# A change to a kernel

A Trainium2 kernel in raw Bass. Each change is traced through the code before it is run; then its result is given, and at the end why.

## The inputs

From the reference program:

~~~python
kernel_name = 'mk_seq_preln_d1_jaxref_r8_59a9e0'
~~~

The reference program's inputs, by name, type and shape:

~~~text
L0_attn_hidden_states: float32 [16, 512, 128]
L0_attn_Wq: float32 [128, 128]
L0_attn_Wk: float32 [128, 128]
L0_attn_Wv: float32 [128, 128]
L0_attn_Wg: float32 [128, 128]
L0_attn_Wo: float32 [128, 128]
L0_attn_lepe_w: float32 [128, 1, 5]
L0_attn_lepe_b: float32 [128]
L0_ffn_gate_w: float32 [8, 128]
L0_ffn_w1: float32 [8, 128, 512]
L0_ffn_b1: float32 [8, 512]
L0_ffn_w2: float32 [8, 512, 128]
L0_ffn_b2: float32 [8, 128]
~~~

## The kernel

This version passes the check below. Parts that the changes do not touch are left out, as marked.

~~~python
from contextlib import ExitStack
import numpy as np
import concourse.bass as bass
from concourse import mybir
ALU = mybir.AluOpType
ACT = mybir.ActivationFunctionType
F32 = mybir.dt.float32
F32R = mybir.dt.float32r
BF16 = mybir.dt.bfloat16
U32 = mybir.dt.uint32
AX_X = mybir.AxisListType.X
P = 128
NB = 16
S = 512
SUB = S // P
N_TOK = NB * S
D = 128
H = 8
DK = D // H
TAPS = 5
PAD = TAPS // 2
E = 8
TOP_K = 2
F = 512
FC = F // P
EPS = 1e-5
ND = D + H
TS = 512
TSUB = TS // P
CAP = N_TOK + TS
N_TILES = (TOP_K * N_TOK + E * (TS - 1)) // TS
ROW = D + E
WPACK = 2 * F
BPACK = FC + 1 + E
WBLOCK = 2 * WPACK + BPACK
NBUF = 3
N_GROUPS = N_TILES // NBUF
DOWN_LAG = 2
ADD_LAG = 5
N_H = DOWN_LAG + 1
N_XT = 2
LEAD = 2
N_YROW = 5
LOW_ROW = 32
MORE_GOT = 4
N_GOT = N_YROW + MORE_GOT
CASTS_FROM = 1
CASTS_TO = 7
LAST_PLAIN = 8
N_FIRST = 4
N_EARLY = E + 1
EARLY_FROM = -(-(E * (TS - 1) + (N_EARLY - 1) * TS + 1) // (TOP_K * S))
EARLY_AT = EARLY_FROM + 4
TAILS_AT, TAILS_IN, TABLE_AT = 4, 3, N_EARLY - 1
PAIR = NB - 2
ROUNDS = N_TOK // TS
RE = ROUNDS * E
REGION = CAP // TS
DUMP = E * REGION
CUMS = 2 * N_TILES + 2
KEYS = CUMS + NB * E
UNTIL = KEYS + RE
OUT_ROWS = (DUMP + 4) * TS
N_CLEAR = 28
CLEAR = OUT_ROWS // P * D // N_CLEAR
N_PROJ = 5
FIRST = {"ident": P}
WPROJ = {"w_proj": N_PROJ * D}
SECOND = {"lepe_rows": TAPS * D, "cos_t": S, "sin_t": S, "head_mask": ND, "before": P}
LATE = {"w_o": D, "lepe_b": 1, "gate_t": E, "expert_no": E, "region": SUB * E}
TABLE = {"entry_e": E, "entry_from": 1, "entry_val": 2, "entry_no": 1, "entry_row": RE, "tile_no": N_TILES,
         "ring_no": N_TILES, "dump_row": N_TILES}
X_GROUPS = ((0, 1), (1, 2), (2, 4), (4, 8), (8, 12), (12, 16))
def build(nc, x, first, w_proj, second, late, tables_k, table, w_experts, b_experts, out):
    rows_in = nc.dram_tensor("rows_in", ((DUMP + NBUF) * TS, ROW), F32, kind="Internal").ap()
    rows_out = nc.dram_tensor("rows_out", (OUT_ROWS, D), F32, kind="Internal").ap()
    with ExitStack() as ctx:
        def sb(name, shape, dt=F32):
            return ctx.enter_context(nc.sbuf_tensor(name, shape, dt))
        def bank(name, n=1):
            return ctx.enter_context(nc.psum_tensor(name, [P, n * 512], F32))
        def sem(name):
            return ctx.enter_context(nc.semaphore(name))
        def part(whole, widths, name):
            names = list(widths)
            at = sum(widths[n] for n in names[:names.index(name)])
            return whole[:, at:at + widths[name]]
# ... lines 88 to 121 left out
        nb = [sb(f"nb{i}", [P, 2 * SUB]) for i in range(2)]
        lgs = sb("lgs", [P, 2 * SUB, E])
        lg = sb("lg", [P, 2 * SUB, E])
        ex = sb("ex", [P, 2 * SUB, E])
# ... lines 126 to 128 left out
        oh16 = sb("oh16", [P, 2 * SUB, E], BF16)
        top8 = sb("top8", [P, 2 * SUB, E])
        top_at = sb("top_at", [P, 2 * SUB, E], U32)
        tmp16 = sb("tmp16", [P, TOP_K, 2 * SUB, E])
        red = sb("red", [P, 2 * SUB])
# ... lines 134 to 164 left out
        def sa(name, shape, dt=F32):
            return attention.enter_context(nc.sbuf_tensor(name, shape, dt))
# ... lines 167 to 215 left out
        def w_part(block, n, low):
            return block[:, low * WPACK + n * P:low * WPACK + (n + 1) * P]
        def b_part(block, at, n):
            return block[:, 2 * WPACK + at:2 * WPACK + at + n].bitcast(F32)
        qp = bank("qp", 2)
        kvp = bank("kvp", 2)
        KV, CV, GW, XB = [bank(n) for n in ("kv", "conv", "gate_wo", "rows")]
        HB, YB, TY, XT = [qp[:, 0:512], qp[:, 512:1024], kvp[:, 0:512]], [kvp[:, 512:1024], KV[:]], GW, CV
        names = """first_in wproj_in late_in second_in tabk_in table_in wraw_in0 wraw_in1 bres_in x_in0 x_in1 x_in2 x_in3 x_in4 x_in5
            consts_set ends_clear ones_set wsplit w_high w_low bef_set
            st1_ready st2_ready mv1_ready mv2_ready ve_ready ln_log ln_rs nb_ready xn_ready xnT_psum xnTh_ready xnTl_ready
            q_psum qp_psum q_sin q_rot kvp_psum k_sin ktok_ready vtok_ready conv_psum g_psum g_saved
            kv_psum vs_psum v_row v_low v_ends ks_masked num_psum rden_ready att_ready a_tr o_ready
            wo_psum x2_ready yn_ready w_kept y_tr yT_ready gate_psum lgs_ready
            lg_sub ex_ready rt oh_ready rank_psum rk_read slots_ready scat0 scat1 scat2 scat3 scat4
            tail_set early_read touch_e pos_e key_psum_e cum_psum_e pick_e table_psum_e table_e cum_psum fill_ready tails_in dummy_in tb diag_ready touch_psum pick_ready table_psum table_ready need_ready
            xg_in0 xg_in1 xg_in2 wst_in0 wst_in1 wst_in2 x_tr xTh_ready xTl_ready wsel_ready wv_ready
            h_psum h_silu h_high h_cast h_low y_psum yT_saved yo_tr yo_ready stored0 stored1 stored2
# ... lines 234 to 236 left out
        def after(eng, name, n, alone=False):
            if n <= 0:
                return
            eng.wait_ge(s[name], n)
            if alone:
                eng.nop(nofuse=True)
        block = ctx.enter_context(nc.Block())
        def cast_early(n):
            return CASTS_FROM * FC <= n < CASTS_TO * FC and n % 2 == 0
        def early_casts(n):
            return len([k for k in range(n) if cast_early(k)])
        def hbank(t, c):
            return HB[(t * FC + c) % len(HB)]
        def on(i, lag):
            return 0 <= i - lag < NB
        def halved_in(i):
            return [e for e in range(E) if (e // 2 if e < E - 2 else e - E // 2 + 1) == i]
        def has_ln(i):
            return on(i, -2) or on(i, 2)
        def all_of(n):
            return min(n, NB)
        def real(t):
            return 0 <= t < N_TILES
        def tiles_until(b):
            return min(max(TOP_K * (b + 1) + E - 1, N_EARLY + E), N_TILES)
# ... lines 262 to 264 left out
        def added(t):
            return add_at.index(t) if t in add_at else None
        def plain(b):
            return b >= NB - LAST_PLAIN
        def fills(n, ring):
            return n // ring + 1
        def x_arrived(eng, b):
            for g, (lo, hi) in enumerate(X_GROUPS):
                if lo == b:
                    after(eng, f"x_in{g}", 16, alone=True)
        def ranks_of(f):
            if f == PAIR - 1:
                return KV[:, 3 * D:3 * D + SUB * E]
            return XB[:, max(f - PAIR, 0) * SUB * E:(max(f - PAIR, 0) + 1) * SUB * E]
        def routed(b):
            return slice(max(b - PAIR, 0) * SUB, (max(b - PAIR, 0) + 1) * SUB)
        def rows_of(b):
            return yrow[b % N_YROW]
        def rows_free(eng, b):
            after(eng, f"scat{b % N_YROW}", b // N_YROW * (SUB * TOP_K * 16), alone=True)
        xv = x.rearrange("(b j p) d -> p (b j) d", p=P, j=SUB)
        ov = out.rearrange("(b j p) d -> p (b j) d", p=P, j=SUB)
        def batch(v, b, n=1):
            return v[:, b * SUB:(b + n) * SUB, :]
        @block.sync
        def _(sp):
            def load_x(g):
                lo, hi = X_GROUPS[g]
                sp.dma_start(batch(xres, lo, hi - lo), batch(xv, lo, hi - lo)).then_inc(s[f"x_in{g}"], 16)
# ... lines 294 to 300 left out
            def load_expert(e):
                after(sp, "w_low", e - 1)
                sp.dma_start(wraw[e % 2][:], w_experts[e]).then_inc(s[f"wraw_in{e % 2}"], 16)
# ... lines 304 to 319 left out
            def clear(n):
                sp.dma_start(pieces[:, n * CLEAR:(n + 1) * CLEAR].rearrange("p (n w) -> p n w", w=TSUB * D),
                             zeros.unsqueeze(1).to_broadcast([P, CLEAR // (TSUB * D), TSUB * D])).then_inc(s["clear_in"], 16)
# ... lines 323 to 325 left out
            def fill_end(e):
                r = sp.value_load(fill_at[0:1, e:e + 1], min_val=e * CAP, max_val=e * CAP + N_TOK)
                sp.dma_start(rows_in[bass.ds(r, TS), :].rearrange("(p j) w -> p j w", p=P), tail[:]).then_inc(s["tails_in"], 16)
            def scattered(n):
                for r in range(N_YROW):
                    sp.wait_ge(s[f"scat{r}"], fills(n - 1 - r, N_YROW) * (SUB * TOP_K * 16))
            rows_at = {}
            def load_rows(t):
                r = sp.value_load((trow_e if t < N_EARLY else trow)[0:1, t:t + 1], min_val=0, max_val=DUMP * TS + (NBUF - 1) * TS)
                rows_at[t] = r
                after(sp, "x_tr", t - NBUF + 1)
                after(sp, "wv_ready", t - NBUF + 1)
                sp.dma_start(xg[t % NBUF][:], rows_in[bass.ds(r, TS), :].rearrange("(p j) w -> p j w", p=P)
                             ).then_inc(s[f"xg_in{t % NBUF}"], 16)
            def load_weights(t):
                e = sp.value_load((texp_e if t < N_EARLY else texp)[0:1, t:t + 1], min_val=0, max_val=E - 1)
                after(sp, "yT_saved", t - NBUF + 1)
                sp.dma_start(wst[t % NBUF][:].bitcast(F32),
                             wres[:, bass.ds(e, 1), :].rearrange("p a w -> p (a w)").bitcast(F32)
                             ).then_inc(s[f"wst_in{t % NBUF}"], 16)
            def store_rows(t):
                after(sp, "yo_ready", t + 1)
                sp.dma_start(rows_out[bass.ds(rows_at[t], TS), :].rearrange("(p j) w -> p j w", p=P), yo[t % NBUF][:]
                             ).then_inc(s[f"stored{t % NBUF}"], 16)
            sp.wait_ge(s["w_low"], E)
            sp.wait_ge(s["bres_in"], 16)
            sp.wait_ge(s["clear_in"], N_CLEAR * 16)
            sp.wait_ge(s["table_e"], 2)
            scattered(EARLY_FROM)
            for name in ("conv_psum", "k_sin", "vtok_ready", "ks_masked", "q_rot"):
                sp.wait_ge(s[name], NB)
            load_weights(0)
            load_rows(0)
            def leave(b):
                after(sp, "combined", b + 1)
                sp.dma_start(batch(ov, b), batch(xres, b)).then_inc(s["out_in"], 16)
# ... lines 362 to 364 left out
                    store_rows(t - NBUF)
                    sp.wait_ge(s["table_ready"], 2)
                    sp.wait_ge(s["tails_in"], E * 16)
                    sp.wait_ge(s["dummy_in"], NBUF * 16)
                    scattered(NB)
                    load_rows(t + 1)
                else:
                    if real(t + 1):
                        load_rows(t + 1)
                    if real(t) and t > 0:
                        load_weights(t)
                    if real(t - NBUF):
                        store_rows(t - NBUF)
                if t == TAILS_AT:
                    sp.wait_ge(s["fill_ready"], 1)
                if TAILS_AT <= t < TAILS_AT + TAILS_IN:
                    for e in range((t - TAILS_AT) * E // TAILS_IN, (t - TAILS_AT + 1) * E // TAILS_IN):
                        fill_end(e)
                if added(t - 2) is not None:
                    leave(added(t - 2))
            for k in range(NBUF):
                sp.wait_ge(s[f"stored{k}"], N_GROUPS * 16)
            sp.wait_ge(s["out_in"], NB * 16)
        @block.tensor
        def _(pe):
            def transposes(dst, src, name):
                for j in range(SUB):
                    last = nc.tensor.transpose(dst[:, j * P:(j + 1) * P], src(j), idn)
                last.then_inc(s[name], 1)
            def product(dst, w_h, w_l, r_h, r_l, first, last, done=None):
                nc.tensor.matmul(dst, w_h, r_h, start=first, stop=False)
                nc.tensor.matmul(dst, w_l, r_h, start=False, stop=False)
                third = nc.tensor.matmul(dst, w_h, r_l, start=False, stop=last)
                if done:
                    third.then_inc(s[done], 1)
                return third
            def project(dst, n, par, name):
                product(dst, wproj_h[:, n, :], wproj_l[:, n, :], xnT_h[par][:, PAD:PAD + S], xnT_l[par][:, PAD:PAD + S],
                        True, True).then_inc(s[name], 1)
            def keys_values(par, subtiles):
                for j in subtiles:
                    rows = slice(PAD + j * P, PAD + (j + 1) * P)
                    dst = kvp[:, 2 * j * D:2 * (j + 1) * D]
                    nc.tensor.matmul(dst, xnT_h[par][:, rows], wproj_h[:, 3:5, :], start=True, stop=False)
                    nc.tensor.matmul(dst, xnT_h[par][:, rows], wproj_l[:, 3:5, :], start=False, stop=False)
                    last = nc.tensor.matmul(dst, xnT_l[par][:, rows], wproj_h[:, 3:5, :], start=False, stop=True)
                return last
            def rank(f):
                after(pe, "oh_ready", f + 1)
                after(pe, "rt", PAIR * RT_STEPS + 9 if f > PAIR else 0)
                if f == PAIR - 1:
                    after(pe, "ks_masked", NB)
                    after(pe, "table_e", 2)
                else:
                    after(pe, "xnTl_ready", all_of(f + 5))
                    after(pe, "lgs_ready", all_of(f + 1) if f < PAIR else NB)
                at = routed(f).start
                dst = ranks_of(f).rearrange("p (j e) -> p j e", j=SUB)
                nc.tensor.matmul(dst, bef16[:], oh16[:, at:at + SUB, :], start=True, stop=True)
                if f > 0:
                    nc.tensor.matmul(dst, one16[:], cum16[:, f - 1:f, :].to_broadcast([P, SUB, E]), start=False, stop=True,
                                     skip_group_check=True)
                for k in range(SUB - 1):
                    last = nc.tensor.matmul(dst[:, k + 1:SUB], one16[:], oh16[:, at + k:at + k + 1, :].to_broadcast([P, SUB - 1 - k, E]),
                                            start=False, stop=True, skip_group_check=True)
                last.then_inc(s["rank_psum"], 1)
            def leave_attention(d):
                after(pe, "o_ready", d + 1)
                after(pe, "g_saved", all_of(d + 2))
                for j in range(SUB):
                    last = nc.tensor.matmul(GW[:, j * D:(j + 1) * D], oT[:, j * P:(j + 1) * P], wo,
                                            start=True, stop=True)
                last.then_inc(s["wo_psum"], 1)
            def rows_to_gate(e):
                after(pe, "yn_ready", e + 1)
                after(pe, "xnTl_ready", all_of(e + 4))
                after(pe, "rk_read", min(e, PAIR - 1))
                after(pe, "lgs_ready", e)
                transposes(XB, lambda j: rows_of(e)[:, j, 0:D], "y_tr")
            def gate(e):
                after(pe, "yT_ready", e + 1)
                for j in range(SUB):
                    last = nc.tensor.matmul(XB[:, j * E:(j + 1) * E], yT[:, j * P:(j + 1) * P], gateT,
                                            start=True, stop=True)
                last.then_inc(s["gate_psum"], 1)
            early = KV[:, 2 * D:2 * D + RE]
            def early_table(i):
                if i == EARLY_AT:
                    after(pe, "rt", (EARLY_FROM - 1) * RT_STEPS + 9)
                    nc.tensor.matmul(early[:, 0:EARLY_FROM * E], one16[:], cum16[:, 0:EARLY_FROM, :].rearrange("p b e -> p (b e)"),
                                     start=True, stop=True).then_inc(s["cum_psum_e"], 1)
                if i == EARLY_AT + 1:
                    pe.wait_ge(s["early_read"], 1)
                if i == EARLY_AT + 2:
                    pe.wait_ge(s["touch_e"], 1)
                    nc.tensor.matmul(early, one16[:], diag16[:], start=True, stop=True).then_inc(s["key_psum_e"], 1)
                if i == EARLY_AT + 3:
                    pe.wait_ge(s["early_read"], 2)
                    pe.wait_ge(s["pick_e"], 1)
                    nc.tensor.matmul(early[0:1, 0:N_EARLY], val16[:, 0:1], pick16[:, 0:N_EARLY], start=True, stop=True)
                    nc.tensor.matmul(early[0:1, N_EARLY:2 * N_EARLY], val16[:, 1:2], pick16[:, 0:N_EARLY], start=True, stop=True
                                     ).then_inc(s["table_psum_e"], 1)
                if i == EARLY_AT + 4:
                    pe.wait_ge(s["table_e"], 2)
            pe.wait_ge(s["first_in"], 16)
            pe.wait_ge(s["wproj_in"], 16)
            pe.wait_ge(s["ones_set"], 1)
            def step(i, par):
                b, c, o = i, i - 1, 1 - par
                if on(i, 1):
                    after(pe, "vtok_ready", c + 1)
                    nc.tensor.matmul(kvp[:, 0:D], xsum[o][:].to_broadcast([P, P]), wproj[:, 4, :], start=True, stop=True).then_inc(s["vs_psum"], 1)
                    after(pe, "ktok_ready", c + 1)
                    after(pe, "ks_masked", c)
                    early_table(i)
                    for j in range(SUB):
                        last = nc.tensor.matmul(KV[:, 0:D + 1], ktok[:, j, :], vtok[:, j, :],
                                                start=(j == 0), stop=(j == SUB - 1))
                    last.then_inc(s["kv_psum"], 1)
                if on(i, 0):
                    after(pe, "xnTl_ready", b + 1)
                    after(pe, "att_ready", b - 1)
                    if i == 0:
                        pe.wait_ge(s["wsplit"], 2)
                    project(qp[:, 0:512], 0, par, "q_psum")
                    project(qp[:, 512:1024], 1, par, "qp_psum")
                if on(i, 4):
                    rank(i - 4)
                if on(i, 2):
                    leave_attention(i - 2)
                if on(i, 0):
                    after(pe, "v_low", b)
                    keys_values(par, range(2))
                if on(i, 1):
                    after(pe, "ks_masked", c + 1)
                    after(pe, "v_ends", 1)
                    after(pe, "v_row", c + 1)
                    after(pe, "q_rot", c + 1)
                    if on(i, 0):
                        after(pe, "q_sin", b + 1)
                    after(pe, "v_low", c + 1)
                    for n in range(2):
                        both = qp[:, n * 512:n * 512 + 2 * ND]
                        nc.tensor.matmul(both, ends_r[:], vrow[:].unsqueeze(1).to_broadcast([P, 2, ND]), start=True, stop=True)
                        for j in range(2 * n, 2 * n + 2):
                            at = n * 512 + j % 2 * ND
                            last = nc.tensor.matmul(qp[:, at:at + ND], qrot[o][:, j * P:(j + 1) * P], kvbd[:],
                                                    start=False, stop=True, skip_group_check=True)
                    last.then_inc(s["num_psum"], 1)
                if on(i, 3):
                    rows_to_gate(i - 3)
                if on(i, 0):
                    keys_values(par, range(2, SUB)).then_inc(s["kvp_psum"], 1)
                if on(i, 3):
                    gate(i - 3)
                if on(i, 1):
                    after(pe, "att_ready", c + 1)
                    for j in range(SUB):
                        last = nc.tensor.matmul(CV[:, j * P:(j + 1) * P], att[:, j, :], idn, start=False, stop=True,
                                                is_transpose=True, skip_group_check=True)
                    last.then_inc(s["a_tr"], 1)
                if on(i, 0):
                    if on(i, 2):
                        after(pe, "x2_ready", i - 1)
                    project(GW[:], 2, par, "g_psum")
                if on(i, -1):
                    after(pe, "xn_ready", i + 2)
                    after(pe, "xnTl_ready", i + 1)
                    if on(i, 3):
                        after(pe, "lgs_ready", i - 2)
                    transposes(XB, lambda j: xn[:, j, :], "xnT_psum")
                if on(i, 0):
                    after(pe, "o_ready", b)
                    if i == 0:
                        pe.wait_ge(s["late_in"], 16)
                        pe.wait_ge(s["second_in"], 16)
                        pe.wait_ge(s["wsplit"], 5)
                        pe.wait_ge(s["bef_set"], 1)
                    for t in range(TAPS):
                        product(CV[:], wconv_h[:, t, :], wconv_l[:, t, :], xnT_h[par][:, t:t + S], xnT_l[par][:, t:t + S],
                                t == 0, t == TAPS - 1, "conv_psum" if t == TAPS - 1 else None)
            for i in range(-LEAD, NB + 1):
                step(i, i % 2)
            def drain(t, c):
                if (t, c) == (0, 1):
                    rows_to_gate(NB - 1)
                if (t, c) == (0, 2):
                    gate(NB - 1)
                if (t, c) == (1, 3):
                    after(pe, "lgs_ready", NB)
                    after(pe, "rt", PAIR * RT_STEPS + 10)
                    nc.tensor.matmul(XB[:, CUMS:CUMS + NB * E], one16[:], cum16[:].rearrange("p b e -> p (b e)"), start=True, stop=True
                                     ).then_inc(s["cum_psum"], 1)
                    rank(NB - 2)
                    rank(NB - 1)
                if (t, c) == (3, 2):
                    pe.wait_ge(s["rk_read"], NB)
                    pe.wait_ge(s["diag_ready"], 1)
                    nc.tensor.matmul(XB[:, KEYS:KEYS + RE], one16[:], diag16[:], start=True, stop=True)
                    nc.tensor.matmul(XB[:, UNTIL:UNTIL + NB], one16[:], rest16[:], start=True, stop=True
                                     ).then_inc(s["touch_psum"], 1)
                if (t, c) == (4, 2):
                    pe.wait_ge(s["pick_ready"], 1)
                    nc.tensor.matmul(XB[0:1, 0:N_TILES], val16[:, 0:1], pick16[:], start=True, stop=True)
                    nc.tensor.matmul(XB[0:1, N_TILES:2 * N_TILES], val16[:, 1:2], pick16[:], start=True, stop=True
                                     ).then_inc(s["table_psum"], 1)
            def rows_to_features(t):
                after(pe, f"xg_in{t % NBUF}", fills(t, NBUF) * 16)
                after(pe, "xTl_ready", t)
                transposes(XT, lambda j: xg[t % NBUF][:, j, 0:D], "x_tr")
            def up(t, c):
                n = t * FC + c
                w = wst[t % NBUF]
                if c == 0:
                    after(pe, f"wst_in{t % NBUF}", fills(t, NBUF) * 16)
                    after(pe, "xTl_ready", t + 1)
                after(pe, "h_silu", n - len(HB) + 1)
                product(hbank(t, c), w_part(w, c, 0), w_part(w, c, 1),
                        xT_h[t % N_XT][:], xT_l[t % N_XT][:], True, True).then_inc(s["h_psum"], 1)
# ... lines 584 to 592 left out
            def features_to_rows(t):
                after(pe, "yT_saved", t + 1)
                after(pe, "yo_ready", t)
                after(pe, "x2_ready", NB)
                transposes(TY, lambda j: yTs[:, j * P:(j + 1) * P], "yo_tr")
# ... lines 598 to 617 left out
        def _(act):
# ... lines 619 to 622 left out
            def split_high(e):
                after(act, f"wraw_in{e % 2}", (e // 2 + 1) * 16)
                nc.scalar.copy(wres[:, e, 0:WPACK], wraw[e % 2][:]).then_inc(s["w_high"], 1)
            def apply(dst, x_batch, at, o, done):
                for j in range(SUB):
                    last = nc.scalar.activation(dst[:, j, 0:D], xres[:, x_batch * SUB + j, :], ACT.Identity,
                                                bias=nb[o][:, at + j:at + j + 1], scale=rs[o][:, at + j:at + j + 1])
                last.then_inc(s[done], 1)
            def spreads(i):
                after(act, "ve_ready", i + 3)
                after(act, "ln_rs", i + 2)
                nc.scalar.activation(ln_ve[:], ve[:], ACT.Ln).then_inc(s["ln_log"], 1)
                after(act, "ln_log", i + 3)
                after(act, "xn_ready", all_of(i + 1))
                after(act, "yn_ready", i - 3)
                nc.scalar.activation(rs[i % 2][:], ln_ve[:], ACT.Exp, scale=-0.5).then_inc(s["ln_rs"], 1)
            def rows_normal(e):
                o = e % 2
                after(act, "nb_ready", e + 5, alone=True)
                rows_free(act, e)
                apply(rows_of(e), e, SUB, o, "yn_ready")
            def save_rows(e):
                after(act, "y_tr", e + 1)
                after(act, "gate_psum", e)
                nc.scalar.copy(yT[:], XB[:]).then_inc(s["yT_ready"], 1)
            def save_logits(e):
                after(act, "gate_psum", e + 1)
                after(act, "rt", (min(e, PAIR) - 1) * RT_STEPS + 2 if e > 0 else 0)
                nc.scalar.copy(lgs[:, routed(e)], XB[:, 0:SUB * E].rearrange("p (j e) -> p j e", j=SUB)).then_inc(s["lgs_ready"], 1)
            def exponents(e, n=1):
                after(act, "lg_sub", e + n)
                nc.scalar.activation(ex[:, 0:n * SUB], lg[:, 0:n * SUB], ACT.Exp).then_inc(s["ex_ready"], n)
# ... lines 655 to 698 left out
            def drain(t, c):
                if (t, c) == (0, 1):
                    save_rows(NB - 1)
                if (t, c) == (0, 2):
                    save_logits(NB - 1)
                if (t, c) == (0, 3):
                    exponents(PAIR, 2)
            def x_high(t):
                after(act, "x_tr", t + 1)
                after(act, "h_psum", (t - N_XT + 1) * FC)
                nc.scalar.copy(xT_h[t % N_XT][:], XT[:]).then_inc(s["xTh_ready"], 1)
            def weigh(t):
                after(act, "wv_ready", t + 1)
                after(act, f"stored{t % NBUF}", t // NBUF * 16, alone=True)
                after(act, "yo_tr", t + 1)
                for j in range(TSUB):
                    last = nc.scalar.activation(yo[t % NBUF][:, j, :], TY[:, j * D:(j + 1) * D], ACT.Copy,
                                                scale=wv[t % NBUF][:, j:j + 1])
                last.then_inc(s["yo_ready"], 1)
# ... lines 718 to 802 left out
                def second(j):
                    nc.gpsimd.indirect_dma_start(
                        got[b % N_GOT][:, j, :], None, rows_out,
                        bass.IndirectOffsetOnAxis(ap=slots[:, b, 1, j:j + 1], axis=0)).then_inc(s[f"got1_{b % N_GOT}"], 16)
# ... lines 807 to 810 left out
                        after(pool, "combined", b - N_FIRST + 1, alone=True)
                    for j in range(SUB):
                        nc.gpsimd.indirect_dma_start(
                            first_got[b % N_FIRST][:, j, :], None, rows_out,
                            bass.IndirectOffsetOnAxis(ap=slots[:, b, 0, j:j + 1], axis=0)).then_inc(s[f"got0_{b % N_GOT}"], 16)
                    return
                for j in range(SUB):
                    second(j)
                    nc.gpsimd.indirect_dma_start(
                        xres[:, b * SUB + j, :], None, rows_out,
                        bass.IndirectOffsetOnAxis(ap=slots[:, b, 0, j:j + 1], axis=0),
                        compute_op=ALU.add).then_inc(s[f"got0_{b % N_GOT}"], 16)
            pool.wait_ge(s["need_ready"], 1)
            for b in range(NB):
                gather(b)
        @block.vector
        def _(dve):
            for i in range(2):
                nc.vector.memset(xnT_h[i][:].bitcast(F32), 0.0)
                nc.vector.memset(xnT_l[i][:].bitcast(F32), 0.0)
            for i in range(2):
                nc.vector.memset(mv[i][:], 0.0)
            nc.vector.memset(pos[:], 0.0).then_inc(s["consts_set"], 1)
            dve.wait_ge(s["consts_set"], 2)
            dve.wait_ge(s["ones_set"], 1)
            nc.vector.tensor_copy(ends_r[:], ends[:])
            nc.vector.tensor_copy(vrow[:, D:ND], v_end[:]).then_inc(s["v_ends"], 1)
            def statistic(i, par, n):
                second, j = n // SUB % 2 == 0, n % SUB
                at = SUB + j if second else j
                if not on(i, 2 if second else -2):
                    return
                count = i - 1 if second else i + 3
                st_sem, mv_sem = ("st2_ready", "mv2_ready") if second else ("st1_ready", "mv1_ready")
                if n < 2 * SUB:
                    if j == 0:
                        after(dve, mv_sem, count - 1, alone=True)
                        if second:
                            after(dve, "x2_ready", count, alone=True)
                        else:
                            x_arrived(dve, count - 1)
                    last = nc.vector.bn_stats(st[:, at, :], xres[:, (count - 1) * SUB + j, :])
                    if j == SUB - 1:
                        last.then_inc(s[st_sem], 1)
                else:
                    if j == 0:
                        after(dve, st_sem, count, alone=True)
                        after(dve, "nb_ready", i + 1, alone=True)
                    last = nc.vector.bn_aggr(mv[par][:, at, :], st[:, at, :])
                    if j == SUB - 1:
                        last.then_inc(s[mv_sem], 1)
            def variances(i, par):
                after(dve, "mv1_ready", min(i + 3, NB))
                after(dve, "mv2_ready", i - 1)
                after(dve, "ln_rs", i + 2)
                nc.vector.tensor_scalar(ve[:], mv[par][:, :, 1], EPS, None, ALU.add).then_inc(s["ve_ready"], 1)
            def low_tokens(i, o):
                if on(i, -1):
                    after(dve, "xnTh_ready", i + 2)
                    after(dve, "conv_psum", i)
                    nc.vector.tensor_tensor(xnT_l[o][:, PAD:PAD + S], XB[:], xnT_h[o][:, PAD:PAD + S].bitcast(F32),
                                            ALU.subtract).then_inc(s["xnTl_ready"], 1)
            def bc(ap, n):
                return ap[:, 0:n * SUB].unsqueeze(2).to_broadcast([P, n * SUB, E])
            def by_batch(ap, n):
                return ap.rearrange("p (n j) e -> p n j e", n=n)
            def each(table, n):
                return table.unsqueeze(1).to_broadcast([P, n, SUB, E])
            def chain(n, i=NB, par=0):
                done = [n]
                def link(ins, between=None):
                    done[0] = done[0] + 1
                    ins.then_inc(s["rt"], 1)
                    if between is not None and i < NB:
                        if between < 4 * SUB:
                            statistic(i, par, between)
                        else:
                            early_piece(i, between - 4 * SUB)
                    after(dve, "rt", done[0])
                return link
            def top_values(b, i=NB, par=0, n=1):
                link, w = chain(b * RT_STEPS, i, par), slice(0, n * SUB)
                after(dve, "lgs_ready", b + n)
                for j in range(n * SUB):
                    last = nc.vector.max(top8[:, j, :], lgs[:, j, :])
                link(last, 5)
                after(dve, "ex_ready", b)
                nc.vector.tensor_tensor(lg[:, w], lgs[:, w], top8[:, w, 0:1].to_broadcast([P, n * SUB, E]), ALU.subtract
                                        ).then_inc(s["lg_sub"], n)
                for j in range(n * SUB):
                    last = nc.vector.max_index(top_at[:, j, :], top8[:, j, :], lgs[:, j, :])
                link(last, 6)
            def one_hots(link, at, n):
                w, wide = slice(0, n * SUB), [P, TOP_K, n * SUB, E]
                link(nc.vector.tensor_tensor(oh[:, :, w], expert_no.unsqueeze(1).unsqueeze(1).to_broadcast(wide),
                                             top_at[:, w, 0:TOP_K].rearrange("p j k -> p k j").unsqueeze(3).to_broadcast(wide),
                                             ALU.is_equal), at)
            def normalise(b, link, i, par, n):
                w = slice(0, n * SUB)
                after(dve, "ex_ready", b + n)
                link(nc.vector.tensor_reduce(red[:, w], ex[:, w], AX_X, ALU.add), 13)
                link(nc.vector.reciprocal(red[:, w], red[:, w]), 14)
                low_tokens(i, 1 - par)
                link(nc.vector.tensor_tensor(pr[:, w], ex[:, w], bc(red, n), ALU.mult), 15)
            def keep(b, link, i, par, at, n):
                w = slice(0, n * SUB)
                link(nc.vector.tensor_tensor(ohs[:, w], oh[:, 0, w], oh[:, 1, w], ALU.add), at)
                if has_ln(i) and i < NB:
                    variances(i, par)
                after(dve, "rank_psum", b)
                nc.vector.tensor_copy(oh16[:, w], ohs[:, w]).then_inc(s["oh_ready"], n)
                for k in range(n):
                    rows_free(dve, b + k)
                    nc.vector.tensor_tensor(rows_of(b + k)[:, :, D:D + E], ohs[:, k * SUB:(k + 1) * SUB],
                                            pr[:, k * SUB:(k + 1) * SUB], ALU.mult).then_inc(s["w_kept"], 1)
                link(nc.vector.tensor_reduce(msum[:, 0:n], ohs[:, w].rearrange("p (n j) e -> p n e j", n=n), AX_X, ALU.add), at + 1)
                for k in range(n):
                    if b + k == 0:
                        link(nc.vector.tensor_copy(cum16[:, 0, :], msum[:, 0]))
                    else:
                        link(nc.vector.tensor_tensor(cum16[:, b + k, :], cum16[:, b + k - 1, :], msum[:, k], ALU.add), at + 2)
            def choose(b, i, par):
                top_values(b, i, par)
                if i < NB:
                    for k in range(7, 12):
                        statistic(i, par, k)
                link = chain(b * RT_STEPS + 2, i, par)
                one_hots(link, 12, 1)
                normalise(b, link, i, par, 1)
                keep(b, link, i, par, 16, 1)
                if i < NB:
                    for k in range(3, 5):
                        early_piece(i, k)
            def place(b, n=1):
                link, w = chain(b * RT_STEPS + 8 + n), slice(0, n * SUB)
                after(dve, "rank_psum", b + n)
                ranks = ranks_of(b) if n == 1 else XB[:, 0:n * SUB * E]
                nc.vector.tensor_tensor(by_batch(rk[:, w], n), ranks.rearrange("p (n j e) -> p n j e", n=n, j=SUB), each(reg0, n),
                                        ALU.add).then_inc(s["rk_read"], n)
                after(dve, "rk_read", b + n)
                link(nc.vector.tensor_tensor(tmp16[:, :, w], oh[:, :, w], rk[:, w].unsqueeze(1).to_broadcast([P, TOP_K, n * SUB, E]),
                                             ALU.mult))
                link(nc.vector.tensor_reduce(slot_f[:, :, w], tmp16[:, :, w], AX_X, ALU.add))
                nc.vector.tensor_copy(slots[:, b:b + n].rearrange("p n k j -> p k n j"),
                                      slot_f[:, :, w].rearrange("p k (n j) -> p k n j", n=n)).then_inc(s["slots_ready"], n)
            def shifts(i):
                o = 1 - i % 2
                after(dve, "ln_rs", i + 2)
                after(dve, "xn_ready", all_of(i))
                after(dve, "yn_ready", i - 4)
                nc.vector.scalar_tensor_tensor(nb[o][:], mv[o][:, :, 0], -1.0, rs[o][:], ALU.mult,
                                               ALU.mult).then_inc(s["nb_ready"], 1)
            def residual(d):
                after(dve, "wo_psum", d + 1)
                nc.vector.tensor_tensor(batch(xres, d), GW[:].rearrange("p (j d) -> p j d", j=SUB), batch(xres, d),
                                        ALU.add).then_inc(s["x2_ready"], 1)
            def split_low(e):
                after(dve, "w_high", e + 1)
                nc.vector.tensor_tensor(wres[:, e, WPACK:2 * WPACK], wraw[e % 2][:], wres[:, e, 0:WPACK].bitcast(F32),
                                        ALU.subtract).then_inc(s["w_low"], 1)
            def split_projections():
                dve.wait_ge(s["first_in"], 16)
                dve.wait_ge(s["wproj_in"], 16)
                nc.vector.tensor_copy(wproj_h[:], wproj).then_inc(s["wsplit"], 1)
                dve.wait_ge(s["wsplit"], 1)
                nc.vector.tensor_tensor(wproj_l[:], wproj, wproj_h[:].bitcast(F32), ALU.subtract).then_inc(s["wsplit"], 1)
            def split_convolution():
                dve.wait_ge(s["second_in"], 16)
                dve.wait_ge(s["late_in"], 16)
                nc.vector.tensor_tensor(wconv[:], lrows, wproj[:, 4:5, :].to_broadcast([P, TAPS, D]),
                                        ALU.mult).then_inc(s["wsplit"], 1)
                nc.vector.tensor_copy(bef16[:], bef).then_inc(s["bef_set"], 1)
                dve.wait_ge(s["wsplit"], 3)
                nc.vector.tensor_copy(wconv_h[:], wconv[:]).then_inc(s["wsplit"], 1)
                dve.wait_ge(s["wsplit"], 4)
                nc.vector.tensor_tensor(wconv_l[:], wconv[:], wconv_h[:].bitcast(F32), ALU.subtract).then_inc(s["wsplit"], 1)
                dve.wait_ge(s["tabk_in"], 16)
            def step(i, par):
                b, c, d, o = i, i - 1, i - 2, 1 - par
                if i == -1:
                    split_projections()
                if i == 0:
                    split_convolution()
                if on(i, 1):
                    after(dve, "kv_psum", c + 1)
                    after(dve, "num_psum", c)
                    nc.vector.tensor_tensor(kvbd[:, 0:D], KV[:, 0:D], hmask[:, 0:D], ALU.mult)
                    nc.vector.tensor_scalar(kvbd[:, D:ND], hmask[:, D:ND], KV[:, D:D + 1], None,
                                            ALU.mult).then_inc(s["ks_masked"], 1)
                    after(dve, "v_row", c + 1)
                    low = slice(LOW_ROW, LOW_ROW + 1)
                    nc.vector.tensor_tensor(vrow[low, 0:D], kvp[low, 0:D], vrow[low, 0:D].bitcast(F32),
                                            ALU.subtract).then_inc(s["v_low"], 1)
                    early_read(i)
                if on(i, 0):
                    after(dve, "q_psum", b + 1)
                    after(dve, "q_rot", b)
                    nc.vector.tensor_tensor(q_c[:], qp[:, 0:512], cosT, ALU.mult)
                    if on(i, 4):
                        place(i - 4)
                    if has_ln(i - 1):
                        shifts(i)
                    after(dve, "qp_psum", b + 1)
                    nc.vector.tensor_tensor(q_s[:], qp[:, 512:1024], sinT, ALU.mult).then_inc(s["q_sin"], 1)
                if has_ln(i - 1) and not on(i, 0):
                    shifts(i)
                if on(i, 4) and not on(i, 0):
                    place(i - 4)
                if on(i, 2):
                    residual(d)
                hurry = i >= NB
                if not hurry:
                    for n in range(SUB + 1):
                        statistic(i, par, n)
                if on(i, 1):
                    after(dve, "num_psum", c + 1)
                    v = qp[:].rearrange("p (n m) -> p n m", n=2)[:, :, 0:2 * ND].rearrange("p n (j m) -> p n j m", j=2)
                    nc.vector.reciprocal(rden[:].rearrange("p (n j) h -> p n j h", n=2), v[:, :, :, D:ND]
                                         ).then_inc(s["rden_ready"], 1)
                    after(dve, "rden_ready", c + 1)
                    after(dve, "a_tr", c)
                    for n in range(2):
                        last = nc.vector.tensor_tensor(
                            att[:, 2 * n:2 * n + 2, :].rearrange("p j (h e) -> p j h e", h=H),
                            v[:, n, :, 0:D].rearrange("p j (h e) -> p j h e", h=H),
                            rden[:, 2 * n:2 * n + 2, :].unsqueeze(3).to_broadcast([P, 2, H, DK]), ALU.mult)
                    last.then_inc(s["att_ready"], 1)
                if hurry:
                    for n in range(4 * SUB):
                        statistic(i, par, n)
                    if has_ln(i):
                        variances(i, par)
                if on(i, 0):
                    after(dve, "kvp_psum", b + 1)
                    after(dve, "ktok_ready", b)
                    k = kvp[:].rearrange("p (j c) -> p j c", j=SUB)[:, :, 0:D]
                    nc.vector.tensor_tensor(k_c[:], k, tabk[:, 0], ALU.mult)
                    def halves(v, t):
                        return v.rearrange("p j (h t e) -> p j h t e", h=H, t=2)[:, :, :, t, :]
                    for t in range(2):
                        last_k = nc.vector.tensor_tensor(halves(k_s[:], t), halves(k, 1 - t), halves(tabk[:, 1], t), ALU.mult)
                    last_k.then_inc(s["k_sin"], 1)
                if on(i, 1):
                    after(dve, "a_tr", c + 1)
                    after(dve, "wo_psum", c)
                    nc.vector.scalar_tensor_tensor(oT[:], CV[:], lb, gT[o][:], ALU.add,
                                                   ALU.mult).then_inc(s["o_ready"], 1)
                if i == NB:
                    shifts(i + 1)
                if on(i, 3):
                    choose(i - 3, i, par)
                else:
                    for n in range(SUB + 1, 4 * SUB):
                        statistic(i, par, n)
                    low_tokens(i, o)
                    if has_ln(i) and not hurry:
                        variances(i, par)
                for e in halved_in(i):
                    split_low(e)
            tb = [0]
            def link(ins):
                tb[0] += 1
                ins.then_inc(s["tb"], 1)
                dve.wait_ge(s["tb"], tb[0])
            early = KV[:, 2 * D:2 * D + RE]
            def counts(sums, n):
                link(nc.vector.tensor_tensor(cum_sel[:, 0:n, :], sums, entry_e.unsqueeze(1).to_broadcast([P, n, E]), ALU.mult))
                link(nc.vector.tensor_reduce(cum[:, 0:n], cum_sel[:, 0:n, :], AX_X, ALU.add))
                link(nc.vector.tensor_scalar(touched16[:, 0:n], cum[:, 0:n], entry_from, None, ALU.is_gt))
                link(nc.vector.tensor_reduce(n_touched[:], touched16[:, 0:n], AX_X, ALU.add))
            def order(keys):
                link(nc.vector.scalar_tensor_tensor(key_row[:], keys, float(RE), entry_row, ALU.mult, ALU.subtract))
                link(nc.vector.tensor_scalar(ahead[:], key_row[:], key[:], None, ALU.is_gt))
                link(nc.vector.tensor_reduce(pos[:], ahead[:], AX_X, ALU.add))
            def early_read(i):
                if i == EARLY_AT:
                    dve.wait_ge(s["cum_psum_e"], 1)
                    nc.vector.tensor_tensor(cum_sel[:, 0:EARLY_FROM, :], early[:, 0:EARLY_FROM * E].rearrange("p (b e) -> p b e", b=EARLY_FROM),
                                            entry_e.unsqueeze(1).to_broadcast([P, EARLY_FROM, E]), ALU.mult).then_inc(s["early_read"], 1)
                if i == EARLY_AT + 2:
                    dve.wait_ge(s["key_psum_e"], 1)
                    nc.vector.scalar_tensor_tensor(key_row[:], early, float(RE), entry_row, ALU.mult, ALU.subtract
                                                   ).then_inc(s["early_read"], 1)
                if i == EARLY_AT + 3:
                    dve.wait_ge(s["table_psum_e"], 1)
                    nc.vector.tensor_scalar(trow_e[:], early[0:1, 0:N_EARLY], float(DUMP), float(TS), ALU.add, ALU.mult
                                            ).then_inc(s["table_e"], 1)
                    nc.vector.tensor_copy(texp_e[:], early[0:1, N_EARLY:2 * N_EARLY]).then_inc(s["table_e"], 1)
            def early_piece(i, k):
                def piece(ins):
                    tb[0] += 1
                    ins.then_inc(s["tb"], 1)
                at, n = (i - EARLY_AT, k), EARLY_FROM
                if k < {-1: 1, 0: 5, 1: 2, 2: 5, 3: 1}.get(at[0], 0):
                    after(dve, "tb", tb[0])
                if at == (-1, 0):
                    dve.wait_ge(s["table_in"], 16)
                    nc.vector.tensor_copy(val16[:], entry_val)
                if at == (0, 0):
                    dve.wait_ge(s["early_read"], 1)
                    piece(nc.vector.tensor_reduce(cum[:, 0:n], cum_sel[:, 0:n, :], AX_X, ALU.add))
                if at == (0, 1):
# ... lines 1113 to 1123 left out
                if at == (2, 0):
                    dve.wait_ge(s["early_read"], 2)
                    piece(nc.vector.tensor_scalar(ahead[:], key_row[:], key[:], None, ALU.is_gt))
                if at == (2, 1):
# ... lines 1128 to 1137 left out
            def table_counts():
                dve.wait_ge(s["cum_psum"], 1)
                sums = XB[:, CUMS:CUMS + NB * E].rearrange("p (b e) -> p b e", b=NB)
                nc.vector.tensor_tensor(fill_at[:], sums[0:1, NB - 1, :], reg0[0:1, 0, :], ALU.add).then_inc(s["fill_ready"], 1)
                counts(sums, NB)
            def table_keys():
                nc.vector.tensor_scalar(valid[:], n_touched[:], 1.0, None, ALU.min)
                nc.vector.tensor_scalar(rest16[:], touched16[:], rest[:], None, ALU.mult)
                link(nc.vector.scalar_tensor_tensor(n_touched[:], sel[:], float(2 * NB), n_touched[:], ALU.mult, ALU.add))
                nc.vector.scalar_tensor_tensor(key[:], n_touched[:], float(RE), entry_no, ALU.mult, ALU.subtract)
                nc.vector.tensor_scalar(diag16[:], idn, n_touched[:], None, ALU.mult).then_inc(s["diag_ready"], 1)
            def table_order():
                dve.wait_ge(s["touch_psum"], 1)
                order(XB[:, KEYS:KEYS + RE])
                nc.vector.tensor_scalar(pick16[:], tile_no, pos[:], valid[:], ALU.is_equal, ALU.mult).then_inc(s["pick_ready"], 1)
            def table_needs():
                until = XB[0:1, UNTIL:UNTIL + NB]
                link(nc.vector.tensor_tensor(need_g[:], ring_no[0:1].unsqueeze(1).to_broadcast([1, NB, NBUF, N_GROUPS]),
                                             until.unsqueeze(2).unsqueeze(3).to_broadcast([1, NB, NBUF, N_GROUPS]), ALU.is_lt))
                link(nc.vector.tensor_reduce(need_s[:], need_g[:], AX_X, ALU.add))
                nc.vector.tensor_scalar(need_u[:], need_s[:], 16.0, 16.0, ALU.mult, ALU.max).then_inc(s["need_ready"], 1)
            def table_rows():
                dve.wait_ge(s["table_psum"], 1)
                link(nc.vector.tensor_scalar(trow_f[:], XB[0:1, 0:N_TILES], float(DUMP), float(TS), ALU.add, ALU.mult))
                nc.vector.tensor_copy(texp[:], XB[0:1, N_TILES:2 * N_TILES]).then_inc(s["table_ready"], 1)
                link(nc.vector.scalar_tensor_tensor(tdump[:], trow_f[:], float(DUMP * TS), dump_row[0:1, :], ALU.is_equal, ALU.mult))
                nc.vector.tensor_tensor(trow[:], trow_f[:], tdump[:], ALU.add).then_inc(s["table_ready"], 1)
# ... lines 1165 to 1192 left out
            def x_low(t):
                after(dve, "xTh_ready", t + 1)
                nc.vector.tensor_tensor(xT_l[t % N_XT][:], XT[:], xT_h[t % N_XT][:].bitcast(F32),
                                        ALU.subtract).then_inc(s["xTl_ready"], 1)
# ... lines 1197 to 1239 left out
RT_STEPS = 11
LAST_STEP = N_TILES + ADD_LAG + 4
_INS = ["x", "first", "w_proj", "second", "late", "tables_k", "table", "w_experts", "b_experts"]
def rope_tables():
    inv = (np.float32(1.0) / np.float32(10000.0) ** (np.arange(0, DK, 2, dtype=np.float32) / np.float32(DK))).astype(np.float32)
    freqs = np.arange(S, dtype=np.float32)[:, None] * inv[None, :]
    emb = np.concatenate([freqs, freqs], axis=1)
    sign = np.where(np.arange(DK) < DK // 2, -1.0, 1.0).astype(np.float32)
    cos = np.tile(np.cos(emb).astype(np.float32), (1, H))
    sin = np.tile(np.sin(emb).astype(np.float32) * sign[None, :], (1, H))
    return cos, sin
def head_masks():
    head = np.arange(D) // DK
    full = (head[:, None] == head[None, :]).astype(np.float32)
    each = (head[:, None] == np.arange(H)[None, :]).astype(np.float32)
    return np.concatenate([full, each], axis=1) * np.float32(DK ** -0.5)
def constants():
# ... lines 1257 to 1261 left out
    return {
# ... lines 1263 to 1265 left out
        "region": np.tile(experts * CAP, (P, SUB)),
# ... lines 1267 to 1276 left out
def kernel(**inputs):
# ... lines 1278 to 1303 left out
    for name in _INS:
        a = np.ascontiguousarray(lay[name])
        arrays[f"in_{name}"] = a
        args.append(nc.dram_tensor(f"in_{name}", a.shape, mybir.dt.from_np(a.dtype), kind="ExternalInput").ap())
    args.append(nc.dram_tensor("out_x", (N_TOK, D), F32, kind="ExternalOutput").ap())
# ... lines 1309 to 1312 left out
~~~

## The check

Each version is built for the chip and then run in the instruction-level simulator with its race detector on. The run must end, and the outputs must be finite and agree with the reference within bounds. A version can fail by a data race, a semaphore race, a deadlock, NaN or inf, wrong values, a read of memory that it has not written, or a refusal by the build. The simulator fills memory that was never written with NaN and refuses most reads of bytes that still belong to an earlier tile.

## Change 1, to the kernel above

~~~diff
--- before.py
+++ after.py
@@ -448,24 +448,25 @@
                                             start=True, stop=True)
                 last.then_inc(s["gate_psum"], 1)
             early = KV[:, 2 * D:2 * D + RE]
+            def early_wait(i):
+                if i in (EARLY_AT + 1, EARLY_AT + 3):
+                    pe.wait_ge(s["early_read"], (i - EARLY_AT + 1) // 2)
             def early_table(i):
                 if i == EARLY_AT:
+                    after(pe, "ks_masked", i)
                     after(pe, "rt", (EARLY_FROM - 1) * RT_STEPS + 9)
                     nc.tensor.matmul(early[:, 0:EARLY_FROM * E], one16[:], cum16[:, 0:EARLY_FROM, :].rearrange("p b e -> p (b e)"),
                                      start=True, stop=True).then_inc(s["cum_psum_e"], 1)
-                if i == EARLY_AT + 1:
-                    pe.wait_ge(s["early_read"], 1)
                 if i == EARLY_AT + 2:
+                    after(pe, "ks_masked", i)
                     pe.wait_ge(s["touch_e"], 1)
                     nc.tensor.matmul(early, one16[:], diag16[:], start=True, stop=True).then_inc(s["key_psum_e"], 1)
                 if i == EARLY_AT + 3:
-                    pe.wait_ge(s["early_read"], 2)
+                    after(pe, "ks_masked", i)
                     pe.wait_ge(s["pick_e"], 1)
                     nc.tensor.matmul(early[0:1, 0:N_EARLY], val16[:, 0:1], pick16[:, 0:N_EARLY], start=True, stop=True)
                     nc.tensor.matmul(early[0:1, N_EARLY:2 * N_EARLY], val16[:, 1:2], pick16[:, 0:N_EARLY], start=True, stop=True
                                      ).then_inc(s["table_psum_e"], 1)
-                if i == EARLY_AT + 4:
-                    pe.wait_ge(s["table_e"], 2)
             pe.wait_ge(s["first_in"], 16)
             pe.wait_ge(s["wproj_in"], 16)
             pe.wait_ge(s["ones_set"], 1)
@@ -476,7 +477,7 @@
                     nc.tensor.matmul(kvp[:, 0:D], xsum[o][:].to_broadcast([P, P]), wproj[:, 4, :], start=True, stop=True).then_inc(s["vs_psum"], 1)
                     after(pe, "ktok_ready", c + 1)
                     after(pe, "ks_masked", c)
-                    early_table(i)
+                    early_wait(i)
                     for j in range(SUB):
                         last = nc.tensor.matmul(KV[:, 0:D + 1], ktok[:, j, :], vtok[:, j, :],
                                                 start=(j == 0), stop=(j == SUB - 1))
@@ -492,6 +493,7 @@
                     rank(i - 4)
                 if on(i, 2):
                     leave_attention(i - 2)
+                early_table(i)
                 if on(i, 0):
                     after(pe, "v_low", b)
                     keys_values(par, range(2))
@@ -894,12 +896,12 @@
                 for j in range(n * SUB):
                     last = nc.vector.max(top8[:, j, :], lgs[:, j, :])
                 link(last, 5)
+                for j in range(n * SUB):
+                    last = nc.vector.max_index(top_at[:, j, :], top8[:, j, :], lgs[:, j, :])
+                link(last, 6)
                 after(dve, "ex_ready", b)
                 nc.vector.tensor_tensor(lg[:, w], lgs[:, w], top8[:, w, 0:1].to_broadcast([P, n * SUB, E]), ALU.subtract
                                         ).then_inc(s["lg_sub"], n)
-                for j in range(n * SUB):
-                    last = nc.vector.max_index(top_at[:, j, :], top8[:, j, :], lgs[:, j, :])
-                link(last, 6)
             def one_hots(link, at, n):
                 w, wide = slice(0, n * SUB), [P, TOP_K, n * SUB, E]
                 link(nc.vector.tensor_tensor(oh[:, :, w], expert_no.unsqueeze(1).unsqueeze(1).to_broadcast(wide),
@@ -1001,7 +1003,6 @@
                     low = slice(LOW_ROW, LOW_ROW + 1)
                     nc.vector.tensor_tensor(vrow[low, 0:D], kvp[low, 0:D], vrow[low, 0:D].bitcast(F32),
                                             ALU.subtract).then_inc(s["v_low"], 1)
-                    early_read(i)
                 if on(i, 0):
                     after(dve, "q_psum", b + 1)
                     after(dve, "q_rot", b)
@@ -1018,6 +1019,7 @@
                     place(i - 4)
                 if on(i, 2):
                     residual(d)
+                early_read(i)
                 hurry = i >= NB
                 if not hurry:
                     for n in range(SUB + 1):
~~~

### Trace

1. The diff, hunk by hunk.
 - PE: new `early_wait(i)` holds the two `early_read` waits (i = 13, 15).
 - PE: `early_table(i)` gains `after(pe, "ks_masked", i)` at i = 12, 14, 15. It loses its `early_read` waits and the `table_e` wait of i = 16. It touches KV columns 256 to 383.
 - PE step: `early_wait(i)` stands where `early_table(i)` stood, before the `kv_psum` group. `early_table(i)` now follows `leave_attention`.
 - DVE `top_values`: the `max_index` loop and its link come before the `ex_ready` wait and the `lg` subtraction (top8, top_at, lgs, lg, rt, lg_sub).
 - DVE step: `early_read(i)` moves from after `v_low` to after `residual(d)`.

2. Constants. `EARLY_FROM` is ceil((8*511 + 8*512 + 1)/1024) = ceil(8185/1024) = 8, so `EARLY_AT` = 12. RE = 128, and `early` is KV[:, 256:384]. The per-batch group writes KV[:, 0:129], and `ranks_of(13)` is KV[:, 384:416]. All share one 2 KiB bank, so any DVE read of KV beside a PE write of KV would be a bank conflict.

3. `early_wait` arithmetic. i = 13 gives (13-12+1)//2 = 1, and i = 15 gives (15-12+1)//2 = 2. These equal the removed values, and they still stand before the `KV[:, 0:D + 1]` matmuls of their step.

4. Does the PE write at i = 12 meet the DVE read of the batch just produced? PE in step 12 issues the group for c = 11 with `kv_psum` = 12. DVE waits `kv_psum` 12 and reads KV twice. The second read carries `then_inc(s["ks_masked"], 1)`, bringing it to 12. PE waits `ks_masked` 12 before the cum matmul. At i = 14 and 15 the same wait asks 14 and 15, which are c + 1 each time. VectorE's queue is strict FIFO by the Trainium skill (PSUM page), so the first read precedes the second. This place is ordered.

5. Does the start=True of the early matmul harm the earlier group? It clears has_written bits for the bank, not data (the Trainium skill, PSUM), and KV[:, 0:129] is complete and already consumed. The next step's j == 0 matmul uses start=True, so nothing accumulates on stale bits. At i = 12 the early sums are read in step 12, and `early_wait(13)` demands `early_read` 1 before that clear.

6. Steps 13 to 15. In step 13 no early matmul runs. In step 14 the kv group runs with no outstanding early reader, since `early_read` 1 was met in 13; then come `ks_masked` 14, `touch_e` 1 and the key matmul. DVE reads it as `early_read` 2, and PE in step 15 waits for 2 before touching KV. The table matmuls then follow `ks_masked` 15 and `pick_e` 1.

7. What replaces `pe.wait_ge(s["table_e"], 2)` at i = 16? DVE in step 15 reads `early[0:1, ...]` into trow_e and texp_e, then later in the same step issues `att` with `last.then_inc(s["att_ready"], 1)`, reaching 15. PE in step 15, after `early_table(15)`, waits `after(pe, "att_ready", c + 1)` = 15 before its CV transposes. The kv group of step 16 lies behind that wait. Both table reads are therefore finished before the write. `rank(13)` keeps its own `table_e` wait.

8. Deadlock, step 12. PE order is kv group, projections, rank(8), leave_attention(10), early_table, keys_values. DVE order is ks_masked, v_low, q_c, place(8), q_s, residual(10), early_read.
 - place(8) needs `rank_psum` 9, issued before early_table.
 - residual(10) needs `wo_psum` 11, also earlier.
 - early_table needs `ks_masked` 12, which DVE gives before any of these.
 - `rt` 7*11 + 9 = 86: batch 7 starts at 77; top_values makes 79, one_hots 80, normalise 83, keep 86, in DVE step 10.
 No wait points forward.

9. Deadlock, steps 14 and 15. `touch_e` and `pick_e` are raised in `early_piece`, partly left out. Before the change DVE already had to pass `early_read(i)` ahead of that step's pieces, and PE waited for those semaphores first. Both must therefore come from earlier steps; moving both ends later within the step, still ahead of `choose`, keeps that. The readers of cum_sel and key_row, pieces (0,0) and (2,0), wait `early_read` 1 and 2 and run inside `choose`, after the moved call.

10. `top_values`, own data. `max_index` reads top8 and lgs after `link(last, 5)` waited rt + 1, and it does not read lg, so it needs no `ex_ready`. The subtraction still waits `ex_ready` b before overwriting lg. one_hots reads top_at after rt + 2. The rt count remains two links. The next overwrite of top8 comes after normalise waited `ex_ready` b + 1, which itself needs `lg_sub`.

11. Is lgs now overwritten under the subtraction? ACT's `save_logits(e)` waits `rt` (min(e, 14) - 1)*11 + 2, the `max_index` count of batch e - 1. Before, the subtraction sat below that count; now it sits above it. The rt guard alone no longer covers the lgs read, so another edge is required.

12. Other edges, e = 1 to 13. `save_logits(e)` waits `gate_psum` e + 1. gate(e) follows `rows_to_gate(e)` in PE order, which waits `rk_read` min(e, 13). `rk_read` e comes from place(e - 1), which DVE issues after choose(e - 1) and its subtraction. Example e = 5: `rk_read` 5 is place(4) in DVE step 8, while the subtraction of batch 4 was in step 7. Example e = 13: `rk_read` 13 is place(12) in step 16, with the subtraction in step 15. Closed on printed lines.

13. e = 14. The guard is rt 145, and `rk_read` stays at 13, giving place(12) only. Batch 13 is chosen in DVE step 16 after place(12), and both batches use lgs[:, 0:4]. The remaining edge is ACT's own order: `exponents(13)` waits `lg_sub` 14, so the subtraction is complete if it precedes `save_logits(14)` on that FIFO queue. Those ACT calls lie in left-out lines. The printed drain has batch 15's logits at (0, 2) and `exponents(PAIR, 2)` at (0, 3), so exponents(13) belongs earlier, but its place against `save_logits(14)` is not printed.

14. e = 15 writes lgs[:, 4:8], since routed(15) starts at SUB. No earlier batch reads those columns, and `top_values(14, n=2)` waits `lgs_ready` 16. No conflict. Moving the subtraction behind `ex_ready` b also cannot stall ACT at the `rt` guard of `save_logits`: rt + 2 now arrives sooner.

15. Legality: no new operand, shape or allocation appears. Both helpers are called for every i from -2 but act only at 12 to 15.

16. Weighing. The KV bank moves are fenced by `ks_masked`, `early_read` and `att_ready`. The riskiest access is the lgs read by the moved subtraction: closed by `after(pe, "rk_read", min(e, PAIR - 1))` up to e = 13, and for e = 14 by `after(act, "lg_sub", e + n)` if ACT issues exponents(13) first, the natural order of a step. The forecast is a pass, with a data race on lgs as the residual risk.

Verdict before the run: it passes the check (chance of passing: 85 in 100).

### Result

The version passed the check. It also gave the right result on a Trainium2 chip.

## Why change 1 passed

A near version failed with a data race:

~~~text
PsumBankConflict: PSUM bank conflict (core 0): PE WRITE(kv) and the earlier DVE READ(kv) both use PSUM bank 4, partitions 0-31, and nothing orders them: the earlier instruction is DVE instruction #598 and engine PE is only synchronized with DVE instructions through #594.
Prior Instruction I-10027 : DVE TensorTensor wait:S[num_psum]>=11 out=[dt.float32@kvbd_set:[[136, 128], [1, 128]]] in=[dt.float32@kv_set:[[512, 128], [1, 128]], dt.float32@second_sb_set+1664:[[1928, 128], [1, 128]]] op=AluOpType.mult 
[cut]
~~~

From that version to this one:

~~~diff
--- before.py
+++ after.py
@@ -449,22 +449,23 @@
                 last.then_inc(s["gate_psum"], 1)
             early = KV[:, 2 * D:2 * D + RE]
+            def early_wait(i):
+                if i in (EARLY_AT + 1, EARLY_AT + 3):
+                    pe.wait_ge(s["early_read"], (i - EARLY_AT + 1) // 2)
             def early_table(i):
                 if i == EARLY_AT:
+                    after(pe, "ks_masked", i)
                     after(pe, "rt", (EARLY_FROM - 1) * RT_STEPS + 9)
                     nc.tensor.matmul(early[:, 0:EARLY_FROM * E], one16[:], cum16[:, 0:EARLY_FROM, :].rearrange("p b e -> p (b e)"),
                                      start=True, stop=True).then_inc(s["cum_psum_e"], 1)
-                if i == EARLY_AT + 1:
-                    pe.wait_ge(s["early_read"], 1)
                 if i == EARLY_AT + 2:
+                    after(pe, "ks_masked", i)
                     pe.wait_ge(s["touch_e"], 1)
                     nc.tensor.matmul(early, one16[:], diag16[:], start=True, stop=True).then_inc(s["key_psum_e"], 1)
                 if i == EARLY_AT + 3:
-                    pe.wait_ge(s["early_read"], 2)
+                    after(pe, "ks_masked", i)
                     pe.wait_ge(s["pick_e"], 1)
                     nc.tensor.matmul(early[0:1, 0:N_EARLY], val16[:, 0:1], pick16[:, 0:N_EARLY], start=True, stop=True)
                     nc.tensor.matmul(early[0:1, N_EARLY:2 * N_EARLY], val16[:, 1:2], pick16[:, 0:N_EARLY], start=True, stop=True
                                      ).then_inc(s["table_psum_e"], 1)
-                if i == EARLY_AT + 4:
-                    pe.wait_ge(s["table_e"], 2)
             pe.wait_ge(s["first_in"], 16)
             pe.wait_ge(s["wproj_in"], 16)
@@ -477,4 +478,5 @@
                     after(pe, "ktok_ready", c + 1)
                     after(pe, "ks_masked", c)
+                    early_wait(i)
                     for j in range(SUB):
                         last = nc.tensor.matmul(KV[:, 0:D + 1], ktok[:, j, :], vtok[:, j, :],
~~~

The early sums share a PSUM bank with the batch product `KV[:, 0:D + 1]`. The change issues `early_table(i)` after that product instead of before it. In step 12, PE can reach the sums matmul while DVE is still reading the product into `kvbd`. `after(pe, "ks_masked", i)` prevents this: with i = 12 it waits for the increment on DVE's second KV read, and VectorE's queue is FIFO.

The near version lacks that line. Its message names the DVE TensorTensor with `wait:S[num_psum]>=11`, the `kvbd[:, 0:D]` read of step 12, where c = 11. It says PE is synchronized only through #594, while the read is #598. The PE instruction is cut off. By elimination it is the sums matmul: the product of step 12 comes before the read, and the product of step 13 already waits `ks_masked` 12. In the original kernel `after(pe, "ks_masked", c)` protected the same matmul, since `early_table(i)` ran before the step's product.

The opposite direction is held by `early_wait` (`early_read` 1 at i = 13, 2 at i = 15) and, for the table reads, by `att_ready` 15 ahead of step 16. The near version also lacks `early_wait` before the product, but its message reports the step 12 fault, so no run here shows what happens without those waits alone. The deciding rule, that nothing may leave a PE write and a DVE read of one bank and 32-partition quadrant unordered, comes from the message and the PSUM page.

The trace in hindsight. The forecast was right, and step 4 decided it: `ks_masked` 12 before the sums matmul, the edge the near version lacks. Step 15 is false if it counts the new helper, `early_wait`: "Both helpers are called for every i from -2"; `early_wait(i)` stands under `if on(i, 1)`, so it is called from i = 1 to 16 and acts at 13 and 15. Step 14 is false: "Moving the subtraction behind `ex_ready` b"; it already stood behind that wait, and `max_index` moved ahead of both. Step 13 and its echo in step 16 rested on left-out ACT lines and a guessed order of `exponents(13)` before `save_logits(14)`; the pass settles that doubt for the simulator only. Step 9 inferred left-out `touch_e` and `pick_e` from the old order, soundly.

To carry over. When a PE matmul is moved past another product in the same PSUM bank, check that it waits for the last DVE read of that product, and that the next product waits for the reads of the moved matmul's result.
